# A change to a kernel

A Trainium2 kernel in raw Bass. Each change is traced through the code before it is run; then its result is given, and at the end why.

## The inputs

From the reference program:

~~~python
kernel_name = 'mk_conv_seq_d2_conv_nchw64_r2_2a6a9c'
~~~

The reference program's inputs, by name, type and shape:

~~~text
x: float32 [8, 32, 128, 128]
L0_conv_conv_w: float32 [72, 32]
L0_conv_bn_gamma: float32 [72]
L0_conv_bn_beta: float32 [72]
L0_conv_bn_mean: float32 [72]
L0_conv_bn_var: float32 [72]
L0_conv_lamb_l: float32 [32]
L0_conv_lamb_h: float32 [32]
L0_conv_inside_all: float32 [32, 1, 1]
L1_conv_w1: float32 [32, 32, 20, 20]
~~~

## The kernel

This version passes the check below. Parts that the changes do not touch are left out, as marked.

~~~python
from contextlib import ExitStack
import numpy as np
import concourse.bass as bass
from concourse import mybir
N, C, H = 8, 32, 128
MODES = 20
GROUPS, TAPS = 8, 9
J, Q, S = 4, 3, 2
PHI = 6
B10 = 10
SLOTS = 16
KINDS = 32
FRQ = S * PHI
PLANE = FRQ * B10
NINT, NCOL, NROW = 2 * PLANE, 2 * FRQ * 8, S * 2 * 4 * B10
NCOEF = NINT + NCOL + NROW
NT = TAPS + 2
NTG = GROUPS * TAPS
NLOG = NTG + 2
TERMS = 6
BLURRED = 4
NCOLS = N + N - BLURRED
GRP = PHI * B10
HALF = 33
NW = 2 * HALF
NF = MODES + 1
TRIPLES = 12
BPAD = 32
REACH = 4
O_TW = 0
O_LH = O_TW + 2 * NW
O_TURN = O_LH + 3 * H
NINV = O_TURN + S * Q * C
O_BT = 4 * PLANE
O_ONE = 0
O_M1 = O_ONE + 1
O_M2 = O_M1 + C
O_M3 = O_M2 + C
O_SEL = O_M3 + C
NTAP = O_SEL + 128
P_L, P_H, P_IN = 0, C, 2 * C
P_GAMMA = 3 * C
P_BETA, P_MEAN, P_VAR = P_GAMMA + 1, P_GAMMA + 2, P_GAMMA + 3
NPAR = P_GAMMA + 4
def frequency(s, j, q):
    a = min(Q * j + q, MODES // 2)
    return a if s == 0 else (MODES - a) % MODES
def column(s, b):
    return b if s == 0 else (MODES - b) % MODES
def channel(p):
    m, hs, g, k = p // 16, p // 8 % 2, p // 4 % 2, p % 4
    return 16 * m + 8 * hs + 2 * k + g
def gaussian():
    k = np.exp(-0.5 * np.arange(-REACH, REACH + 1, dtype=np.float32) ** 2)
    return (k / k.sum()).astype(np.float64)
def blur_matrix(n):
    k = gaussian()
    m = np.zeros((n, n))
    for o in range(n):
        for i in range(2 * REACH + 1):
            m[o, min(max(o + i - REACH, 0), n - 1)] += k[i]
    return m
def forward_tables():
    th = 2 * np.pi / H
# ... lines 65 to 70 left out
        for at in (0, 14):
# ... lines 72 to 96 left out
    for cl in range(4):
        ipar, jj = cl // 2, cl % 2
        for s in range(S):
# ... lines 100 to 106 left out
            for di in (-1, 0, 1):
                for dj in (-1, 0, 1):
                    t = (di + 1) * 3 + dj + 1
                    ang = al[:, None] * di + be[None] * dj
                    inner[cl, t, 0, s] = rho * (np.cos(ang) + np.sin(ang))
                    inner[cl, t, 1, s] = rho * (np.cos(ang) - np.sin(ang))
                    if dj:
                        r, sign = (0, 1) if dj < 0 else (1, -1)
                        for at, z in [(2 * r, np.exp(1j * al * di))] + (
                                [(4 + (0 if di < 0 else 2) + r, np.exp(0.5j * al * di))] if di else []):
                            plus, minus = z.real + z.imag, z.real - z.imag
                            cols[cl, t, 0, s, :, at], cols[cl, t, 1, s, :, at] = plus, -sign * minus
                            if at < 4:
                                cols[cl, t, 0, s, :, at + 1], cols[cl, t, 1, s, :, at + 1] = minus, sign * plus
                    if di:
                        r, sign = (0, 1) if di < 0 else (1, -1)
                        z = np.exp(1j * be * dj)
                        plus, minus = z.real + z.imag, z.real - z.imag
                        rows[cl, t, s, 0, r, 0], rows[cl, t, s, 0, r, 1] = plus, minus
                        rows[cl, t, s, 1, r, 0], rows[cl, t, s, 1, r, 1] = -sign * minus, sign * plus
            inner[cl, TAPS + 1, 0, s] = (al[:, None] == 0) & (be[None] == 0)
    for table in (inner, cols, rows):
        table[:, TAPS] = table[:, TAPS // 2]
    a_part = inner.reshape(4, NT, NINT)
    b_part = np.concatenate([cols.reshape(4, NT, NCOL), rows.reshape(4, NT, NROW)], 2)
    coef = np.concatenate([a_part, b_part[[1, 0, 3, 2]]], 2)
    basis = np.repeat(basis.reshape(4, 4 * PLANE), C, axis=0)
    basis = np.concatenate([basis, np.tile(blur_matrix(N).T.reshape(1, -1), (128, 1))], 1)
    return lt.reshape(H, 128), t2, coef, basis
def inverse_table():
    th = 2 * np.pi / H
    h = np.arange(H)
    kept = np.concatenate([np.arange(HALF), np.arange(H - HALF, H)])
    tw = np.zeros((2, 2, BPAD, H))
    for row in range(MODES + 1):
        b = row % MODES
        tw[0, 0, row], tw[0, 1, row] = np.cos(th * h * b), -np.sin(th * h * (b + 1))
        tw[1, 0, row], tw[1, 1, row] = -np.sin(th * h * b), -np.cos(th * h * (b + 1))
    rows = blur_matrix(H)
    tw = (tw.reshape(128, H) @ rows.T)[:, kept] * (0.5 / (H * H))
    tw[:, HALF] = 0
    lh = np.zeros((3, 128, H))
    for s in range(3):
        for a in range(MODES + 1):
            lh[s, s * NF + a] = rows @ np.cos(th * h * a)
            lh[s, 64 + s * NF + a] = rows @ np.sin(th * h * a)
    wide = np.zeros((128, NINV), np.float32)
    order = np.arange(C).reshape(C // 2, 2).T.reshape(-1)
    kinds = tw.reshape(2, 64, NW).transpose(1, 0, 2).reshape(64, 2 * NW)
    wide[:, O_TW:O_LH] = np.concatenate([kinds, kinds], 0)
    wide[:, O_LH:O_TURN] = lh.reshape(3, 128, H // 2, 2).transpose(1, 0, 3, 2).reshape(128, -1)
    for s in range(S):
        for q in range(Q):
            at = O_TURN + (s * Q + (q if s == 0 else Q - 1 - q)) * C
            wide[q * C:(q + 1) * C, at:at + C] = blur_matrix(C).T[:, order]
    return wide
def tap_table():
    t, g = np.arange(NTG) // GROUPS, np.arange(NTG) % GROUPS
    own = np.array([channel(p) // (C // GROUPS) for p in range(C)])
    table = np.zeros((NLOG, NTAP), np.float32)
    table[:, O_ONE] = 1
    table[:NTG, O_M1:O_M2] = g[:, None] == own[None]
    table[NTG, O_M2:O_M3] = 1
    table[NTG + 1, O_M3:O_SEL] = -1
# ... lines 171 to 176 left out
def hartley_conv_kernel(nc, x, lt_in, t2_in, coef_in, basis_in, inv_in, tap_in, params, conv_wt, mix_w, out):
    fp32 = mybir.dt.float32
    ALU = mybir.AluOpType
    ACT = mybir.ActivationFunctionType
    AX = mybir.AxisListType
    HC = C // 2
    def view(ap, *dims):
        return bass.AP(tensor=ap.tensor, offset=ap.offset, ap=[ap.ap[0], *[list(d) for d in dims]])
    ctx = ExitStack()
    with ctx:
        def sb(name, shape):
            return ctx.enter_context(nc.sbuf_tensor(name, shape, fp32))
        def sem(name):
            return ctx.enter_context(nc.semaphore(name))
        RING = 3
        x_ring = sb("x_ring", [H, RING, HC, 2, H])
        k_lt = sb("k_lt", [H, 128])
        k_t2 = sb("k_t2", [H, 4, S, 64])
# ... lines 195 to 197 left out
        k_tap = sb("k_tap", [NLOG, NTAP])
        par = sb("par", [NLOG, NPAR])
        conv_sb = sb("conv_sb", [C, NTG])
        w_sb = sb("w_sb", [128, S * GRP, C])
        y_sb = sb("y_sb", [128, 2, 4, HC, KINDS])
        data = sb("data", [128, 2, SLOTS, KINDS])
        bn = sb("bn", [NLOG, 8])
# ... lines 205 to 210 left out
        row_prod = sb("row_prod", [128, S, 2, 2, 2 * B10])
        row_half = sb("row_half", [128, S, 2, 2, B10])
        row_fn = sb("row_fn", [128, S, 2, B10])
        col_prod = sb("col_prod", [128, 2 * FRQ, 8])
        terms = sb("terms", [128, 2, PLANE, TERMS])
        xht = sb("xht", [128, 2, PLANE])
        spread = sb("spread", [128, N, PLANE])
        acc = sb("acc", [128, N, PLANE])
        eo = sb("eo", [128, GRP, 3, N])
        eo_raw = sb("eo_raw", [128, N - BLURRED, GRP, 3])
        idle = sb("idle", [128, 256])
        mixin = sb("mixin", [128, GRP, 3, 4, NCOLS])
        mixed = sb("mixed", [Q * C, 2, S, 2, NCOLS, BPAD])
        modes = sb("modes", [128, 2, (HC + 2) * NF + 1])
        cols = sb("cols", [128, 2, TRIPLES, NW])
        rows = x_ring
        ps = ctx.enter_context(nc.psum_tensor("ps", [128, 8, 512], fp32))
        lt_here, t2_here, taps_here, coef_here, inv_here = map(
            sem, ("lt_here", "t2_here", "taps_here", "coef_here", "inv_here"))
        weights_here = [sem(f"weights_here{i}") for i in range(2)]
        x_here = [[sem(f"x_here{u}_{hs}") for hs in range(2)] for u in range(RING)]
        idle_ready, setup, root_done, spreads_done = map(sem, ("idle_ready", "setup", "root_done", "spreads_done"))
        s1_done, y_done, s2_done, d_done = map(sem, ("s1_done", "y_done", "s2_done", "d_done"))
        logit_done, tanh_done, taps_done, sel_done, kb_done, coef_done = map(
            sem, ("logit_done", "tanh_done", "taps_done", "sel_done", "kb_done", "coef_done"))
        row_coef_done, row_step, row_done, col_step, terms_done, xht_done = map(
            sem, ("row_coef_done", "row_step", "row_done", "col_step", "terms_done", "xht_done"))
        spread_done, acc_done, eo_done = map(
            sem, ("spread_done", "acc_done", "eo_done"))
        raw_done = [sem(f"raw_done{i}") for i in range(N - BLURRED)]
        placed_pool = sem("placed_pool")
        zeroed, placed_act, placed_dve, mix_done, mixed_act, mixed_dve, shares_done = map(
            sem, ("zeroed", "placed_act", "placed_dve", "mix_done", "mixed_act", "mixed_dve", "shares_done"))
        gaps_zero, turned, modes_act, modes_dve, t_done, cols_act, cols_dve = map(
            sem, ("gaps_zero", "turned", "modes_act", "modes_dve", "t_done", "cols_act", "cols_dve"))
        f_done, rows_act, rows_dve = map(sem, ("f_done", "rows_act", "rows_dve"))
        out_done = [sem(f"out_done{i}") for i in range(2)]
        B_S2 = 4
        B_COEF = (6,) * (N - 1) + (2,)
        B_SELECT = (7,) * (N - 1) + (1,)
        LOGIT, SELECT, QFN = 16, 400, 256
        B_TURN, B_T, B_F, B_MIX = 1, 3, (5, 6, 7), 4
        def inv(offset, *dims):
            return view(k_inv[:, offset:offset + 1], *dims)
        block = ctx.enter_context(nc.Block())
        CHUNKS = [(s, r, 6 if s == 0 else 5) for s in range(3) for r in range(2)]
        PLACED = (1, 1, 2, 2, 3, 3)
        ROUND = 3
        SHARES = {n: sum(1 if n else 2 for m in range(BLURRED, N) if blur_matrix(N)[n, m]) for n in range(N)}
        def shares_until(n):
            return sum(SHARES[i] for i in range(n + 1))
        @block.sync
        def _(sp):
            by_pair = x.rearrange("n (k g) h w -> n k (g h w)", g=2).rearrange("n k (q e) -> n q k e", e=2 * H)
            def load(n, hs):
                u = n % RING
                if n >= RING:
                    sp.wait_ge(s1_done, (n - RING) * 2 + hs + 1)
                for m in range(2):
                    k = slice(8 * m + 4 * hs, 8 * m + 4 * hs + 4)
                    sp.dma_start(x_ring[:, u, k, :, :].rearrange("q k r w -> q k (r w)"),
                                 by_pair[n, :, k, :]).then_inc(x_here[u][hs], 16)
            sp.dma_start(k_lt[:, :], lt_in).then_inc(lt_here, 16)
            load(0, 0)
            load(0, 1)
            sp.dma_start(par[:, :], params).then_inc(taps_here, 16)
            sp.dma_start(conv_sb[:, :], conv_wt).then_inc(taps_here, 16)
            sp.dma_start(k_tap[:, :], tap_in).then_inc(taps_here, 16)
            sp.dma_start(k_t2[:, :, :, :].rearrange("p a s k -> p (a s k)"), t2_in).then_inc(t2_here, 16)
            load(1, 0)
            load(1, 1)
            load(2, 0)
            for quad in range(4):
                sp.dma_start(k_coef[32 * quad:32 * quad + NT, :], coef_in[quad]).then_inc(coef_here, 16)
            sp.dma_start(k_basis[:, :], basis_in).then_inc(coef_here, 16)
            load(2, 1)
            for n in range(3, N):
                for hs in range(2):
                    load(n, hs)
            part = S * GRP // 2
            for i in range(2):
                cut = slice(i * part, (i + 1) * part)
                sp.dma_start(w_sb[:, cut, :], mix_w[:, cut, :]).then_inc(weights_here[i], 16)
            sp.dma_start(k_inv[:, :], inv_in).then_inc(inv_here, 16)
            out_pair = out.rearrange("n (k g) h w -> n k (g h w)", g=2).rearrange("n k (q e) -> n q k e", e=2 * H)
            for n in range(N):
                u = n % 2
                for s in range(3):
                    sp.wait_ge(rows_act, n * ROUND + PLACED[2 * s])
                    sp.wait_ge(rows_dve, n * ROUND + PLACED[2 * s])
                    sp.dma_start(out_pair[n, :, s:HC:3, :],
                                 rows[:, u, s:HC:3, :, :].rearrange("q k r w -> q k (r w)")
                                 ).then_inc(out_done[u], 16)
            for u in range(2):
                sp.wait_ge(out_done[u], 48 * (N // 2))
        @block.tensor
        def _(pe):
            mm = nc.tensor.matmul
            def keep_busy(count, bank=0):
                for _ in range(count):
                    mm(ps[:, bank, 0:256], idle[:, 0:128], idle[:, :], start=True, stop=True)
            def stage1(n, hs, r):
# ... lines 313 to 322 left out
                if r == 1:
                    last.then_inc(s1_done, 1)
            def stage2(n):
                u = n % 2
# ... lines 327 to 332 left out
                for s in range(S):
                    for wb in range(4):
                        for ipar in range(2):
                            for m in range(2):
                                at = 16 * ipar + 8 * s
                                last = mm(view(ps[64 * ipar:64 * ipar + 64, B_S2 + m, 8 * s:8 * s + 1], (32, HC), (1, 8)),
                                          k_t2[64 * m:64 * m + 64, wb, s, :],
                                          y_sb[64 * m:64 * m + 64, u, wb, :, at:at + 8],
                                          start=(wb == 0), stop=(wb == 3))
                last.then_inc(s2_done, 1)
            def logits(n):
                if n == 0:
                    pe.wait_ge(taps_here, 48)
                pe.wait_ge(d_done, n + 1)
                mm(ps[0:NTG, B_S2, LOGIT:LOGIT + 1], conv_sb[:, :], data[0:C, n % 2, 2, 0:1],
                   start=True, stop=True).then_inc(logit_done, 1)
            def select(n):
                pe.wait_ge(taps_done, n + 1)
                if 1 <= n < N - 1:
                    pe.wait_ge(terms_done, n)
                    pe.wait_ge(row_coef_done, n)
                mm(ps[:, B_SELECT[n], SELECT:SELECT + C], k_tap[:, O_SEL:], taps_by_c[:, :],
                   start=True, stop=True).then_inc(sel_done, 1)
            def coefficients(n):
                if n == 0:
                    pe.wait_ge(coef_here, 80)
                pe.wait_ge(kb_done, n + 1)
                for cl in range(4):
                    mm(ps[32 * cl:32 * cl + 32, B_COEF[n], 0:NINT], kb[32 * cl:32 * cl + NT, :],
                       k_coef[32 * cl:32 * cl + NT, 0:NINT], start=True, stop=True)
                for cl in range(4):
                    r = 32 * (cl ^ 1)
                    last = mm(ps[32 * cl:32 * cl + 32, B_COEF[n] + 1, 0:NCOL + NROW], kb[r:r + NT, :],
                              k_coef[r:r + NT, NINT:], start=True, stop=True)
                last.then_inc(coef_done, 1)
            pe.wait_ge(idle_ready, 1)
            keep_busy(4)
            pe.wait_ge(lt_here, 16)
            for n in range(N):
# ... lines 372 to 383 left out
                if n >= 1:
                    logits(n - 1)
            keep_busy(1)
            select(N - 2)
            stage2(N - 1)
# ... lines 389 to 391 left out
            coefficients(N - 1)
            keep_busy(5)
            pe.wait_ge(inv_here, 16)
            pe.wait_ge(terms_done, N)
            keep_busy(4)
            for half in weights_here:
                pe.wait_ge(half, 16)
            pe.wait_ge(zeroed, 1)
            pe.wait_ge(placed_act, 1)
            pe.wait_ge(placed_dve, 1)
            pe.wait_ge(placed_pool, 3)
            for hi in range(2):
                for bh in range(2):
                    for b in range(5 * bh, 5 * bh + 5):
                        for q in range(Q):
                            at = (b % 5) * 8 * NCOLS
                            grp = (hi * Q + q) * B10 + b
                            for s in range(S):
                                last = mm(ps[q * C:(q + 1) * C, B_MIX + 2 * hi + bh, at:at + 8 * NCOLS],
                                          w_sb[:, s * GRP + grp, :], mixin[:, grp, 1 - s:3 - s, :, :],
                                          start=(s == 0), stop=(s == 1))
                    last.then_inc(mix_done, 1)
            def turn(n):
                if n >= 2:
                    pe.wait_ge(modes_act, n - 1)
                    pe.wait_ge(modes_dve, n - 1)
                if n and SHARES[n]:
                    pe.wait_ge(shares_done, shares_until(n))
                for j in (0, 2, 1, 3):
                    if n == 0 and j < 2:
                        pe.wait_ge(mixed_act, j + 1)
                        pe.wait_ge(mixed_dve, j + 1)
                        if SHARES[0]:
                            pe.wait_ge(shares_done, j + 1)
                    for s in range(S):
                        here = [q for q in range(Q) if (Q * j + q <= MODES // 2 if s == 0
                                                        else 0 < Q * j + q < MODES // 2)]
                        a = Q * j + here[0] if s == 0 else MODES - (Q * j + here[-1])
                        first = here[0] if s == 0 else Q - 1 - here[-1]
                        size = len(here) * HC
                        for quad in range(4):
                            slot = a + quad % 2
                            at = O_TURN + (s * Q + first) * C + quad // 2 * HC
                            last = mm(ps[32 * quad:32 * quad + 32, B_TURN + n % 2, slot * HC:slot * HC + size],
                                      mixed[:, j % 2, s, j // 2, n, :],
                                      view(k_inv[0:Q * C, at:at + 1], (C, len(here)), (1, HC)),
                                      start=True, stop=True)
                last.then_inc(turned, 1)
            def await_modes(n):
                pe.wait_ge(modes_act, n + 1)
                pe.wait_ge(modes_dve, n + 1)
                if n >= 1:
                    pe.wait_ge(cols_act, n)
                    pe.wait_ge(cols_dve, n)
            def to_columns(n, u):
                for t in range(TRIPLES // 2):
                    first = 3 * t * NF
                    for half in range(2):
                        part = slice(64 * half, 64 * half + 64)
                        for kind in range(2):
                            at = O_TW + kind * NW
                            last = mm(ps[64 * kind:64 * kind + 64, B_T + half, t * NW:(t + 1) * NW],
                                      modes[part, u, first:first + 64], k_inv[part, at:at + NW],
                                      start=True, stop=True)
                        if t == TRIPLES // 2 - 1:
                            last.then_inc(t_done, 1)
            def to_rows(n, u, part, next_columns=False):
                if part == 0:
                    pe.wait_ge(cols_act, n + 1)
                    pe.wait_ge(cols_dve, n + 1)
                for k in range(3 * part, 3 * part + 3):
                    s, r, nt = CHUNKS[k]
                    if k >= 3:
                        pe.wait_ge(rows_dve if k % 2 == 0 else rows_act, n * ROUND + PLACED[k - 3])
                    elif n >= 1:
                        pe.wait_ge(rows_dve if k % 2 == 0 else rows_act, (n - 1) * ROUND + PLACED[k + 3])
                    if k == 2 and next_columns:
                        await_modes(n + 1)
                    for g in range(2):
                        last = mm(ps[64 * g:64 * g + 64, B_F[k % 3], 0:nt * NW],
                                  inv(O_LH + s * H + r * H // 2, (1, H // 2)),
                                  cols[:, u, 6 * g:6 * g + nt, :], start=True, stop=True)
                    last.then_inc(f_done, 1)
            pe.wait_ge(gaps_zero, 1)
            turn(0)
            keep_busy(1)
            await_modes(0)
            to_columns(0, 0)
            keep_busy(1)
            for n in range(N):
                if n == 0:
                    to_rows(0, 0, 0)
                    turn(1)
                    await_modes(1)
                else:
                    to_rows(n, n % 2, 0, next_columns=n + 1 < N)
                if n + 1 < N:
                    to_columns(n + 1, (n + 1) % 2)
                if n + 2 < N:
                    turn(n + 2)
                to_rows(n, n % 2, 1)
        def place_modes(copy, half, n):
            part = slice(64 * half, 64 * half + 64)
            return copy(view(modes[part, n % 2, 0:1], (NF, HC), (1, NF)),
                        view(ps[part, B_TURN + n % 2, 0:1], (1, HC), (HC, NF)))
        def place_rows(copy, k, u):
            s, r, nt = CHUNKS[k]
            return copy(view(rows[:, u, s, r, 0:1], (3 * 2 * H, nt), (H - HALF, 2), (1, HALF)),
                        view(ps[:, B_F[k % 3], 0:1], (NW, nt), (HALF, 2), (1, HALF)))
        def unmix(copy, hi, bh):
            for par in range(2):
                at = 5 * bh if par == 0 else MODES - 5 * bh
                step = 1 if par == 0 else -1
                last = copy(view(mixed[:, hi, par, 0, 0, at:at + 1], (BPAD, 2 * NCOLS), (step * B10, 2), (step, 5)),
                            view(ps[0:Q * C, B_MIX + 2 * hi + bh, 4 * NCOLS * par:4 * NCOLS * par + 1],
                                 (1, 2 * NCOLS), (2 * NCOLS, 2), (8 * NCOLS, 5)))
            return last
        def beside(cl):
            return cl % 2 * 2 + cl // 2
        def place_blurred(copy, cl):
            part = slice(C * cl, C * cl + C)
            return copy(view(mixin[part, 0, 0, beside(cl), 0:1], (4 * NCOLS, 3 * GRP), (1, N)),
                        view(eo[part, 0, 0, 0:1], (N, 3 * GRP), (1, N)))
        def make_raw(tt, n):
            i, u = n - BLURRED, n % 2
            plus, minus = xht[:, u, 0:GRP], xht[:, u, GRP:]
            tt(eo_raw[:, i, :, 0], plus, minus, ALU.subtract).then_inc(raw_done[i], 1)
            tt(eo_raw[:, i, :, 1], plus, minus, ALU.add).then_inc(raw_done[i], 1)
            tt(eo_raw[:, i, :, 2], minus, plus, ALU.subtract).then_inc(raw_done[i], 1)
        def place_raw(copy, i, cl):
            part = slice(C * cl, C * cl + C)
            return copy(view(mixin[part, 0, 0, beside(cl), N + i:N + i + 1], (4 * NCOLS, 3 * GRP)),
                        view(eo_raw[part, i, 0, 0:1], (1, 3 * GRP)))
        @block.scalar
        def _(act):
            def spread_taps(n):
                act.wait_ge(logit_done, n + 1)
                act.wait_ge(tanh_done, n + 1)
                nc.scalar.activation(tanh_sb[0:NTG, :], ps[0:NTG, B_S2, LOGIT:LOGIT + 1], ACT.Tanh,
                                     bias=bn[0:NTG, 1:2], scale=bn[0:NTG, 0:1]).then_inc(tanh_done, 1)
                act.wait_ge(tanh_done, n + 2)
                nc.scalar.mul(taps_by_c[:, :], spreads[:, :], tanh_sb[:, 0:1]).then_inc(taps_done, 1)
            def keep_kb(n):
                act.wait_ge(sel_done, n + 1)
                nc.scalar.copy(kb[:, :], ps[:, B_SELECT[n], SELECT:SELECT + C]).then_inc(kb_done, 1)
            def keep_row_coef(n):
                act.wait_ge(coef_done, n + 1)
                if n >= 1:
                    act.wait_ge(row_step, 3 * n - 2)
                nc.scalar.copy(row_coef[:, :], ps[:, B_COEF[n] + 1, NCOL:NCOL + NROW]).then_inc(row_coef_done, 1)
            act.wait_ge(setup, 1)
            nc.scalar.activation(bn[:, 3:4], bn[:, 2:3], ACT.Sqrt).then_inc(root_done, 1)
            nc.scalar.activation(bn[:, 7:8], bn[:, 2:3], ACT.Tanh)
            act.wait_ge(taps_here, 48)
            nc.scalar.copy(tanh_sb[:, :], k_tap[:, O_ONE:O_ONE + 1]).then_inc(tanh_done, 1)
            act.wait_ge(spreads_done, 2)
            for n in range(1, N + 1):
                if n >= 2:
                    keep_kb(n - 2)
                    if n == N:
                        place_blurred(nc.scalar.copy, 1)
                        place_blurred(nc.scalar.copy, 2)
                    keep_row_coef(n - 2)
                if n == N - 1:
                    act.wait_ge(eo_done, 3)
                    act.wait_ge(zeroed, 1)
                    place_blurred(nc.scalar.copy, 0)
                spread_taps(n - 1)
            keep_kb(N - 1)
            act.wait_ge(raw_done[0], 3)
            place_raw(nc.scalar.copy, 0, 0)
            keep_row_coef(N - 1)
            place_raw(nc.scalar.copy, 0, 1)
            for i, classes in ((1, (0, 1)), (2, (0, 1)), (3, (0,))):
                act.wait_ge(raw_done[i], 3)
                for cl in classes:
                    last = place_raw(nc.scalar.copy, i, cl)
            last.then_inc(placed_act, 1)
            for i in range(2):
                act.wait_ge(mix_done, 2 * i + 1)
                unmix(nc.scalar.copy, i, 0).then_inc(mixed_act, 1)
            def modes_step(n, u):
                act.wait_ge(turned, n + 1)
                if n >= 2:
                    act.wait_ge(t_done, n * 2 - 2)
                place_modes(nc.scalar.copy, 0, n).then_inc(modes_act, 1)
            def cols_step(n, u):
                act.wait_ge(t_done, n * 2 + 1)
                nc.scalar.copy(cols[:, u, 0:6, :], ps[:, B_T, 0:6 * NW]).then_inc(cols_act, 1)
            def rows_step(n, chunks):
                if n == 0 and chunks[0] < 3:
                    act.wait_ge(zeroed, 2)
                if n >= 2 and chunks[0] < 3:
                    act.wait_ge(out_done[n % 2], n // 2 * 48)
                for k in chunks:
                    act.wait_ge(f_done, n * 6 + k + 1)
                    place_rows(nc.scalar.copy, k, n % 2).then_inc(rows_act, 1)
            modes_step(0, 0)
            cols_step(0, 0)
            for n in range(N):
                rows_step(n, (0, 2))
                if n == 0:
                    modes_step(1, 1)
                if n + 1 < N:
                    cols_step(n + 1, (n + 1) % 2)
                if n + 2 < N:
                    modes_step(n + 2, n % 2)
                rows_step(n, (4,))
        @block.vector
        def _(dve):
            tt, tr, stt = nc.vector.tensor_tensor, nc.vector.tensor_reduce, nc.vector.scalar_tensor_tensor
            nc.vector.memset(idle[:, :], 0.5).then_inc(idle_ready, 1)
            def setup_taps():
                dve.wait_ge(taps_here, 48)
                nc.vector.tensor_scalar(bn[:, 2:3], par[:, P_VAR:P_VAR + 1], 1e-5, None, ALU.add).then_inc(setup, 1)
                nc.vector.tensor_scalar(gain[:, 0, :], par[:, P_IN:P_IN + C], 1.0, None, ALU.add)
                nc.vector.tensor_scalar(gain[:, 1, :], par[:, P_H:P_H + C], 1.0, None, ALU.add)
                tt(gain[:, 2, :], par[:, P_IN:P_IN + C], par[:, P_L:P_L + C], ALU.mult).then_inc(setup, 1)
                dve.wait_ge(setup, 2)
                tt(gain[:, 3, :], gain[:, 0, :], par[:, P_L:P_L + C], ALU.mult)
                tt(gain[:, 4, :], gain[:, 1, :], k_tap[:, O_M2:O_M3], ALU.mult)
                tt(gain[:, 5, :], gain[:, 2, :], k_tap[:, O_M3:O_SEL], ALU.mult).then_inc(setup, 1)
# ... lines 614 to 618 left out
                dve.wait_ge(root_done, 1)
                nc.vector.reciprocal(bn[:, 4:5], bn[:, 3:4]).then_inc(setup, 1)
                dve.wait_ge(setup, 5)
                tt(bn[:, 5:6], bn[:, 4:5], par[:, P_GAMMA:P_GAMMA + 1], ALU.mult).then_inc(setup, 1)
                dve.wait_ge(setup, 6)
                tt(bn[:, 6:7], bn[:, 5:6], par[:, P_MEAN:P_MEAN + 1], ALU.mult)
                nc.vector.tensor_scalar(bn[:, 0:1], bn[:, 5:6], 1.0 / (H * H), None, ALU.mult).then_inc(setup, 1)
                dve.wait_ge(setup, 7)
                tt(bn[:, 1:2], par[:, P_BETA:P_BETA + 1], bn[:, 6:7], ALU.subtract).then_inc(spreads_done, 1)
            def turn_rows(n, hs):
                dve.wait_ge(s1_done, 2 * n + hs + 1)
                if n >= 2:
                    dve.wait_ge(s2_done, n - 1)
                nc.vector.transpose(view(y_sb[:, n % 2, 0, 8 * hs, 0:1], (KINDS, 8), (KINDS * HC, 4), (1, 32)),
                                    view(ps[:, 2 * hs, 0:1], (1, 1024))).then_inc(y_done, 1)
            def turn_columns(n):
                dve.wait_ge(s2_done, n + 1)
                if n >= 2:
                    dve.wait_ge(row_step, 3 * (n - 2) + 1)
                nc.vector.transpose(data[:, n % 2, :, :].rearrange("p a k -> p (a k)"),
                                    view(ps[:, B_S2, 0:1], (1, SLOTS), (32, C))).then_inc(d_done, 1)
            def products(n):
                u = n % 2
# ... lines 642 to 657 left out
            def total(n):
                dve.wait_ge(terms_done, n + 1)
                dve.wait_ge(row_done, n + 1)
                if n == 2:
                    dve.wait_ge(acc_done, 1)
                elif 2 < n < BLURRED + 2:
                    dve.wait_ge(spread_done, n - 2)
                elif n >= BLURRED + 2:
                    dve.wait_ge(raw_done[n - BLURRED - 2], 3)
                tr(xht[:, n % 2, :], terms[:, n % 2, :, :], AX.X, ALU.add).then_inc(xht_done, 1)
            turn_rows(0, 0)
# ... lines 669 to 680 left out
            dve.wait_ge(zeroed, 1)
            place_blurred(nc.vector.tensor_copy, 3)
            turn_columns(N - 1)
            products(N - 2)
            products(N - 1)
            total(N - 2)
            total(N - 1)
            dve.wait_ge(xht_done, N)
            make_raw(tt, N - 1)
            dve.wait_ge(raw_done[3], 3)
            for cl in (1, 2, 3):
                last = place_raw(nc.vector.tensor_copy, 3, cl)
            last.then_inc(placed_dve, 1)
            for quad in range(4):
                slot = NF - 1 if quad % 2 == 0 else 0
                last = nc.vector.memset(view(ps[32 * quad:32 * quad + 32, B_TURN, slot * HC:slot * HC + 1],
                                             (512, 2), (1, HC)), 0.0)
            last.then_inc(gaps_zero, 1)
            weight = blur_matrix(N)
            def shares(n, his=None):
                first = his or 0
                done = shares_until(n - 1) + first
                for m in range(BLURRED, N):
                    if weight[n, m]:
                        if done == first:
                            dve.wait_ge(mixed_act, 1 + (his != 0))
                            dve.wait_ge(mixed_dve, 1 + (his != 0))
                        if done > shares_until(n - 1) + first:
                            dve.wait_ge(shares_done, done)
                        used = ((BPAD * NCOLS, 8 if his is None else 4), (1, NF))
                        there = view(mixed[:, first, 0, 0, n, 0:1], *used)
                        more = view(mixed[:, first, 0, 0, N + m - BLURRED, 0:1], *used)
                        stt(there, more, float(weight[n, m]), there,
                            op0=ALU.mult, op1=ALU.add).then_inc(shares_done, 1)
                        done += 1
            def modes_step(n, u):
                dve.wait_ge(turned, n + 1)
                if n >= 2:
                    dve.wait_ge(t_done, n * 2 - 2)
                place_modes(nc.vector.tensor_copy, 1, n).then_inc(modes_dve, 1)
            def cols_step(n, u):
                dve.wait_ge(t_done, n * 2 + 2)
                nc.vector.tensor_copy(cols[:, u, 6:TRIPLES, :],
                                      ps[:, B_T + 1, 0:(TRIPLES - 6) * NW]).then_inc(cols_dve, 1)
            def rows_step(n, chunks):
                if n == 0 and chunks[0] < 3:
                    dve.wait_ge(zeroed, 2)
                if n >= 2 and chunks[0] < 3:
                    dve.wait_ge(out_done[n % 2], n // 2 * 48)
                for k in chunks:
                    dve.wait_ge(f_done, n * 6 + k + 1)
                    place_rows(nc.vector.tensor_copy, k, n % 2).then_inc(rows_dve, 1)
            for i in range(2):
                dve.wait_ge(mix_done, 2 * i + 2)
                unmix(nc.vector.tensor_copy, i, 1).then_inc(mixed_dve, 1)
                if SHARES[0]:
                    shares(0, i)
            shares(1)
            modes_step(0, 0)
            cols_step(0, 0)
            shares(2)
            for n in range(N):
                rows_step(n, (1,))
                if n == 0:
                    modes_step(1, 1)
                if n + 1 < N:
                    cols_step(n + 1, (n + 1) % 2)
                if n + 2 < N:
                    modes_step(n + 2, n % 2)
                rows_step(n, (3, 5))
                if n + 3 < N:
                    shares(n + 3)
        @block.gpsimd
        def _(pool):
            tt = nc.gpsimd.tensor_tensor
            nc.gpsimd.memset(mixin[:, :, :, :, :], 0.0)
            nc.gpsimd.memset(mixed[:, :, :, :, :, :], 0.0)
            nc.gpsimd.memset(modes[:, :, :], 0.0).then_inc(zeroed, 1)
            def border_rows(n):
                u = n % 2
                pool.wait_ge(row_coef_done, n + 1)
                if n >= 2:
                    pool.wait_ge(xht_done, n - 1)
                for s in range(S):
                    at = 0 if s == 0 else 14
                    last = tt(view(row_prod[:, s, 0, 0, 0:1], (4 * B10, 2), (2 * B10, 2), (1, 2 * B10)),
                              view(data[:, u, at, 0:1], (0, 2), (KINDS, 2), (1, 2 * B10)),
                              view(row_coef[:, s * 8 * B10:s * 8 * B10 + 1], (4 * B10, 2), (2 * B10, 2), (1, 2 * B10)), ALU.mult)
                last.then_inc(row_step, 1)
                pool.wait_ge(row_step, 3 * n + 1)
                tt(view(row_half[:, 0, 0, 0, 0:1], (2 * B10, 4), (1, 2 * B10)),
                   view(row_prod[:, 0, 0, 0, 0:1], (4 * B10, 4), (1, 2 * B10)),
                   view(row_prod[:, 0, 0, 1, 0:1], (4 * B10, 4), (1, 2 * B10)), ALU.add).then_inc(row_step, 1)
                pool.wait_ge(row_step, 3 * n + 2)
                tt(view(row_fn[:, 0, 0, 0:1], (B10, 4), (1, B10)), view(row_half[:, 0, 0, 0, 0:1], (2 * B10, 4), (1, B10)),
                   view(row_half[:, 0, 0, 1, 0:1], (2 * B10, 4), (1, B10)), ALU.add).then_inc(row_step, 1)
                pool.wait_ge(row_step, 3 * n + 3)
                for s in range(S):
                    last = tt(view(terms[:, u, s * GRP, 4:5], (1, 2), (TERMS * B10, PHI), (TERMS, B10)),
                              view(k_basis[:, 2 * PLANE + s * GRP:2 * PLANE + s * GRP + 1], (PLANE, 2), (B10, PHI), (1, B10)),
                              view(row_fn[:, s, 0, 0:1], (B10, 2), (0, PHI), (1, B10)), ALU.mult)
                last.then_inc(row_done, 1)
            def blur(n):
                lo, hi = max(n - REACH, 0), min(n + REACH, N - 1) + 1
                pool.wait_ge(xht_done, n + 1)
                src = view(xht[:, n % 2, 0:1], (0, hi - lo), (1, PLANE))
                weight = view(k_basis[:, O_BT + n * N + lo:O_BT + n * N + lo + 1], (1, hi - lo), (0, PLANE))
                if n == 0:
                    pool.wait_ge(coef_here, 80)
                    tt(acc[:, lo:hi, :], src, weight, ALU.mult).then_inc(acc_done, 1)
                    return
                pool.wait_ge(acc_done, n)
                tt(spread[:, lo:hi, :], src, weight, ALU.mult).then_inc(spread_done, 1)
                pool.wait_ge(spread_done, n)
                tt(acc[:, lo:hi, :], acc[:, lo:hi, :], spread[:, lo:hi, :], ALU.add).then_inc(acc_done, 1)
            def planes():
                pool.wait_ge(acc_done, BLURRED)
                plus = view(acc[:, 0, 0:1], (PLANE, N), (1, GRP))
                minus = view(acc[:, 0, GRP:GRP + 1], (PLANE, N), (1, GRP))
                for plane, (a, b, op) in enumerate(((plus, minus, ALU.subtract), (plus, minus, ALU.add),
                                                    (minus, plus, ALU.subtract))):
                    tt(view(eo[:, 0, plane, 0:1], (1, N), (3 * N, GRP)), a, b, op).then_inc(eo_done, 1)
            def raw(n, classes):
                pool.wait_ge(xht_done, n + 1)
                make_raw(tt, n)
                pool.wait_ge(raw_done[n - BLURRED], 3)
                for cl in classes:
                    last = place_raw(nc.gpsimd.tensor_copy, n - BLURRED, cl)
                last.then_inc(placed_pool, 1)
                pool.wait_ge(placed_pool, n - BLURRED + 1)
            nc.gpsimd.memset(acc[:, REACH + 1:, :], 0.0)
            for n in range(N):
# ... lines 813 to 821 left out
            pool.wait_ge(s1_done, 2 * N)
            nc.gpsimd.memset(view(rows[:, 0, 0, 0, HALF:HALF + 1], (H, 2 * C), (1, H - 2 * HALF)), 0.0).then_inc(zeroed, 1)
def kernel(**inputs):
    import concourse.bacc as bacc
# ... lines 826 to 839 left out
    def per_channel(a):
        return np.broadcast_to(np.asarray(a).reshape(1, C)[:, order], (NLOG, C))
    def per_tap(a):
        a = np.asarray(a).reshape(GROUPS, TAPS).T.reshape(NTG, 1)
        return np.concatenate([a, a[:2]], 0)
# ... lines 845 to 861 left out
    args = [nc.dram_tensor(k, a.shape, mybir.dt.from_np(a.dtype), kind="ExternalInput").ap()
            for k, a in arrays.items()]
    out = nc.dram_tensor("out", (N, C, H, H), mybir.dt.float32, kind="ExternalOutput").ap()
# ... lines 865 to 868 left out
~~~

## The check

Each version is built for the chip and then run in the instruction-level simulator with its race detector on. The run must end, and the outputs must be finite and agree with the reference within bounds. A version can fail by a data race, a semaphore race, a deadlock, NaN or inf, wrong values, a read of memory that it has not written, or a refusal by the build. The simulator fills memory that was never written with NaN and refuses most reads of bytes that still belong to an earlier tile.

## Change 1, to the kernel above

~~~diff
--- before.py
+++ after.py
@@ -26,6 +26,7 @@
 NF = MODES + 1
 TRIPLES = 12
 BPAD = 32
+ROW0 = BPAD - NF
 REACH = 4
 O_TW = 0
 O_LH = O_TW + 2 * NW
@@ -140,8 +141,8 @@
     tw = np.zeros((2, 2, BPAD, H))
     for row in range(MODES + 1):
         b = row % MODES
-        tw[0, 0, row], tw[0, 1, row] = np.cos(th * h * b), -np.sin(th * h * (b + 1))
-        tw[1, 0, row], tw[1, 1, row] = -np.sin(th * h * b), -np.cos(th * h * (b + 1))
+        tw[0, 0, ROW0 + row], tw[0, 1, row] = np.cos(th * h * b), -np.sin(th * h * (b + 1))
+        tw[1, 0, ROW0 + row], tw[1, 1, row] = -np.sin(th * h * b), -np.cos(th * h * (b + 1))
     rows = blur_matrix(H)
     tw = (tw.reshape(128, H) @ rows.T)[:, kept] * (0.5 / (H * H))
     tw[:, HALF] = 0
@@ -220,7 +221,7 @@
         eo_raw = sb("eo_raw", [128, N - BLURRED, GRP, 3])
         idle = sb("idle", [128, 256])
         mixin = sb("mixin", [128, GRP, 3, 4, NCOLS])
-        mixed = sb("mixed", [Q * C, 2, S, 2, NCOLS, BPAD])
+        mixed = sb("mixed", [Q * C, 2, S, 2, NCOLS, 2 * BPAD])
         modes = sb("modes", [128, 2, (HC + 2) * NF + 1])
         cols = sb("cols", [128, 2, TRIPLES, NW])
         rows = x_ring
@@ -241,8 +242,8 @@
         placed_pool = sem("placed_pool")
         zeroed, placed_act, placed_dve, mix_done, mixed_act, mixed_dve, shares_done = map(
             sem, ("zeroed", "placed_act", "placed_dve", "mix_done", "mixed_act", "mixed_dve", "shares_done"))
-        gaps_zero, turned, modes_act, modes_dve, t_done, cols_act, cols_dve = map(
-            sem, ("gaps_zero", "turned", "modes_act", "modes_dve", "t_done", "cols_act", "cols_dve"))
+        turned, modes_act, modes_dve, t_done, cols_act, cols_dve = map(
+            sem, ("turned", "modes_act", "modes_dve", "t_done", "cols_act", "cols_dve"))
         f_done, rows_act, rows_dve = map(sem, ("f_done", "rows_act", "rows_dve"))
         out_done = [sem(f"out_done{i}") for i in range(2)]
         B_S2 = 4
@@ -413,8 +414,8 @@
                     last.then_inc(mix_done, 1)
             def turn(n):
                 if n >= 2:
-                    pe.wait_ge(modes_act, n - 1)
-                    pe.wait_ge(modes_dve, n - 1)
+                    pe.wait_ge(modes_act, 2 * n - 2)
+                    pe.wait_ge(modes_dve, 2 * n - 2)
                 if n and SHARES[n]:
                     pe.wait_ge(shares_done, shares_until(n))
                 for j in (0, 2, 1, 3):
@@ -429,17 +430,16 @@
                         a = Q * j + here[0] if s == 0 else MODES - (Q * j + here[-1])
                         first = here[0] if s == 0 else Q - 1 - here[-1]
                         size = len(here) * HC
-                        for quad in range(4):
-                            slot = a + quad % 2
-                            at = O_TURN + (s * Q + first) * C + quad // 2 * HC
-                            last = mm(ps[32 * quad:32 * quad + 32, B_TURN + n % 2, slot * HC:slot * HC + size],
+                        for half in range(2):
+                            at = O_TURN + (s * Q + first) * C + half * HC
+                            last = mm(ps[64 * half:64 * half + 64, B_TURN + n % 2, a * HC:a * HC + size],
                                       mixed[:, j % 2, s, j // 2, n, :],
                                       view(k_inv[0:Q * C, at:at + 1], (C, len(here)), (1, HC)),
                                       start=True, stop=True)
                 last.then_inc(turned, 1)
             def await_modes(n):
-                pe.wait_ge(modes_act, n + 1)
-                pe.wait_ge(modes_dve, n + 1)
+                pe.wait_ge(modes_act, 2 * n + 2)
+                pe.wait_ge(modes_dve, 2 * n + 2)
                 if n >= 1:
                     pe.wait_ge(cols_act, n)
                     pe.wait_ge(cols_dve, n)
@@ -472,28 +472,21 @@
                                   inv(O_LH + s * H + r * H // 2, (1, H // 2)),
                                   cols[:, u, 6 * g:6 * g + nt, :], start=True, stop=True)
                     last.then_inc(f_done, 1)
-            pe.wait_ge(gaps_zero, 1)
             turn(0)
-            keep_busy(1)
+            turn(1)
             await_modes(0)
             to_columns(0, 0)
-            keep_busy(1)
             for n in range(N):
-                if n == 0:
-                    to_rows(0, 0, 0)
-                    turn(1)
-                    await_modes(1)
-                else:
-                    to_rows(n, n % 2, 0, next_columns=n + 1 < N)
+                to_rows(n, n % 2, 0, next_columns=n + 1 < N)
                 if n + 1 < N:
                     to_columns(n + 1, (n + 1) % 2)
                 if n + 2 < N:
                     turn(n + 2)
                 to_rows(n, n % 2, 1)
-        def place_modes(copy, half, n):
-            part = slice(64 * half, 64 * half + 64)
-            return copy(view(modes[part, n % 2, 0:1], (NF, HC), (1, NF)),
-                        view(ps[part, B_TURN + n % 2, 0:1], (1, HC), (HC, NF)))
+        def place_modes(copy, quad, n):
+            part, shift = slice(32 * quad, 32 * quad + 32), quad % 2
+            return copy(view(modes[part, n % 2, shift:shift + 1], (NF, HC), (1, MODES)),
+                        view(ps[part, B_TURN + n % 2, 0:1], (1, HC), (HC, MODES)))
         def place_rows(copy, k, u):
             s, r, nt = CHUNKS[k]
             return copy(view(rows[:, u, s, r, 0:1], (3 * 2 * H, nt), (H - HALF, 2), (1, HALF)),
@@ -502,9 +495,9 @@
             for par in range(2):
                 at = 5 * bh if par == 0 else MODES - 5 * bh
                 step = 1 if par == 0 else -1
-                last = copy(view(mixed[:, hi, par, 0, 0, at:at + 1], (BPAD, 2 * NCOLS), (step * B10, 2), (step, 5)),
+                last = copy(view(mixed[:, hi, par, 0, 0, ROW0 + at:ROW0 + at + 1], (2 * BPAD, 2 * NCOLS), (NF, 2), (step * B10, 2), (step, 5)),
                             view(ps[0:Q * C, B_MIX + 2 * hi + bh, 4 * NCOLS * par:4 * NCOLS * par + 1],
-                                 (1, 2 * NCOLS), (2 * NCOLS, 2), (8 * NCOLS, 5)))
+                                 (1, 2 * NCOLS), (0, 2), (2 * NCOLS, 2), (8 * NCOLS, 5)))
             return last
         def beside(cl):
             return cl % 2 * 2 + cl // 2
@@ -574,7 +567,8 @@
                 act.wait_ge(turned, n + 1)
                 if n >= 2:
                     act.wait_ge(t_done, n * 2 - 2)
-                place_modes(nc.scalar.copy, 0, n).then_inc(modes_act, 1)
+                for quad in range(2):
+                    place_modes(nc.scalar.copy, quad, n).then_inc(modes_act, 1)
             def cols_step(n, u):
                 act.wait_ge(t_done, n * 2 + 1)
                 nc.scalar.copy(cols[:, u, 0:6, :], ps[:, B_T, 0:6 * NW]).then_inc(cols_act, 1)
@@ -588,10 +582,9 @@
                     place_rows(nc.scalar.copy, k, n % 2).then_inc(rows_act, 1)
             modes_step(0, 0)
             cols_step(0, 0)
+            modes_step(1, 1)
             for n in range(N):
                 rows_step(n, (0, 2))
-                if n == 0:
-                    modes_step(1, 1)
                 if n + 1 < N:
                     cols_step(n + 1, (n + 1) % 2)
                 if n + 2 < N:
@@ -691,11 +684,6 @@
             for cl in (1, 2, 3):
                 last = place_raw(nc.vector.tensor_copy, 3, cl)
             last.then_inc(placed_dve, 1)
-            for quad in range(4):
-                slot = NF - 1 if quad % 2 == 0 else 0
-                last = nc.vector.memset(view(ps[32 * quad:32 * quad + 32, B_TURN, slot * HC:slot * HC + 1],
-                                             (512, 2), (1, HC)), 0.0)
-            last.then_inc(gaps_zero, 1)
             weight = blur_matrix(N)
             def shares(n, his=None):
                 first = his or 0
@@ -707,9 +695,9 @@
                             dve.wait_ge(mixed_dve, 1 + (his != 0))
                         if done > shares_until(n - 1) + first:
                             dve.wait_ge(shares_done, done)
-                        used = ((BPAD * NCOLS, 8 if his is None else 4), (1, NF))
-                        there = view(mixed[:, first, 0, 0, n, 0:1], *used)
-                        more = view(mixed[:, first, 0, 0, N + m - BLURRED, 0:1], *used)
+                        used = ((2 * BPAD * NCOLS, 8 if his is None else 4), (1, 2 * NF))
+                        there = view(mixed[:, first, 0, 0, n, ROW0:ROW0 + 1], *used)
+                        more = view(mixed[:, first, 0, 0, N + m - BLURRED, ROW0:ROW0 + 1], *used)
                         stt(there, more, float(weight[n, m]), there,
                             op0=ALU.mult, op1=ALU.add).then_inc(shares_done, 1)
                         done += 1
@@ -717,7 +705,8 @@
                 dve.wait_ge(turned, n + 1)
                 if n >= 2:
                     dve.wait_ge(t_done, n * 2 - 2)
-                place_modes(nc.vector.tensor_copy, 1, n).then_inc(modes_dve, 1)
+                for quad in range(2, 4):
+                    place_modes(nc.vector.tensor_copy, quad, n).then_inc(modes_dve, 1)
             def cols_step(n, u):
                 dve.wait_ge(t_done, n * 2 + 2)
                 nc.vector.tensor_copy(cols[:, u, 6:TRIPLES, :],
@@ -739,10 +728,9 @@
             modes_step(0, 0)
             cols_step(0, 0)
             shares(2)
+            modes_step(1, 1)
             for n in range(N):
                 rows_step(n, (1,))
-                if n == 0:
-                    modes_step(1, 1)
                 if n + 1 < N:
                     cols_step(n + 1, (n + 1) % 2)
                 if n + 2 < N:
~~~

### Trace

1. The hunks, in the diff's order.
   - `ROW0 = BPAD - NF` = 32 - 21 = 11. `tw[0, 0]` and `tw[1, 0]` start at row 11; the `[.., 1]` tables stay at row 0.
   - `mixed` grows its last dim from 32 to 64.
   - `gaps_zero` is removed, with its PE wait and the DVE memsets of banks 1 and 2.
   - `turn` waits for `2 * n - 2`. It issues two matmuls of 64 output partitions in place of four of 32, both at slot `a`.
   - `await_modes` waits for `2 * n + 2`.
   - PE runs `turn(1)` right after `turn(0)`; two `keep_busy` calls go.
   - `place_modes` works per quad, with `shift = quad % 2` and MODES = 20 slots.
   - `unmix` writes each value twice, NF apart, with one more AP dim.
   - ACT and DVE `modes_step` increment twice; `modes_step(1, 1)` moves ahead of the loop.
   - `shares` covers `2 * NF` = 42 columns from `ROW0`.

2. Row layout. For par 0, bh 0, `unmix` starts at 11 and writes 11..15 and 21..25; the copy at +21 writes 32..36 and 42..46. With bh 1, rows 0..19 are complete. For par 1, `at` = 20 and then 15 with negative steps, giving rows 20..1. The highest index is 11 + 20 + 21 = 52, below 64. The lowest for par 1 is 11 + 1 = 12. The first copy occupies 11..31 and the second 32..52, so they do not overlap. Columns 0..10 and 53..63, row 20 of s=0 and row 0 of s=1 come from Pool's memset of the whole `mixed`, ordered by PE's `zeroed` wait before the mix.

3. Do the tables match? Output partition p of a half is mixed column p. Quad 0 therefore holds rows at 11..31, which `tw[.., 0, ROW0 + row]` matches. Quad 1 holds rows at 0..20, which `tw[.., 1, row]` matches. Reshape to 64 puts the second table at 32. The other rows of `tw` are zero, multiplying finite zeros. The values agree with the former layout.

4. Slots. Formerly odd quads were written at `a + 1`. Now all are written at `a`, and the copy shifts: even quads fill modes slots 0..19 and odd ones 1..20. The matmuls cover s=0 slots 0..10 and s=1 slots 11..19. The read `(HC, MODES)` takes PSUM words 0..319, all written. Formerly slot 20 of even quads and slot 0 of odd quads were zero through the PSUM memset. Now nobody writes those places in `modes` after `nc.gpsimd.memset(modes[:, :, :], 0.0)`. PE, ACT and DVE all waited on `zeroed` earlier. The removed memset is replaced by that.

5. Bounds in `modes`: k = 15, shift 1 ends at 1 + 315 + 19 = 335, within 336. `to_columns` with t = 5 reads 315..378 of 379, and its tail is still zero.

6. Semaphores. Each image adds 2 to `modes_act` and 2 to `modes_dve`. `await_modes(0)` needs 2, `await_modes(1)` needs 4 and the last needs 16. `turn(2)` needs 2, which is image 0 copied out of bank 1; `turn(7)` needs 12, image 5. Each semaphore has one incrementing engine. For `modes` reuse, `t_done` ≥ 2n - 2 means `to_columns(n-2)` is complete. `t_done` counts are unchanged.

7. Could the earlier `turn(1)` stall? It waits on `shares_until(1)`. DVE issues `shares(0, 0)`, `shares(0, 1)` and `shares(1)` before `modes_step(0, 0)`, needing only the mix and the unmix copies. PE then reaches `await_modes(0)` with `turned` = 2. ACT runs modes 0, cols 0, modes 1, rows. PE in `to_rows(0, 0, 0, True)` waits at k = 2 for modes ≥ 4 and cols ≥ 1, all issued before either engine's first rows wait. `turn(2)` needs `shares(2)`, issued before the loop; `turn(3)` needs `shares(3)`, issued at the end of DVE's trip 0. There is no cycle.

8. PSUM banks without `gaps_zero`. `turn(0)` writes bank 1, last read by ACT's `keep_kb(N-1)`. That read precedes `placed_act`, and `coefficients` also needed its `kb_done`. `turn(1)` writes bank 2, where the last `inner` coefficients sat. `products` is partly left out, but DVE is strict FIFO, and PE waits on both `terms_done` ≥ N and `placed_dve` before the mix. Bank 3 is read by `keep_row_coef`, before `placed_act`. While PE writes bank 2, ACT and DVE read bank 1, in different halves. By the Trainium skill's PSUM page, different banks or different quadrants do not collide.

9. `turn(1)` reads every part of `mixed` at n = 1. `turn(0)` earlier on PE waited for both `mixed_act` and `mixed_dve` ≥ 2. `shares(1)` writes only n = 1, before the count PE awaits. `shares` with stride 64·12 = 768 and count 8 covers 2·2·2 blocks; columns 11..52 are all initialised, so both copies get the blur. PE reads column n only after its shares.

10. Operand rules. Outputs start at partitions 0 and 64 with 64 stationary columns; K = 96 on both operands. The per-quad copies start at 0, 32, 64 and 96. `unmix` now has four free dims after the partition: 24, 2, 2, 5, with a zero step on the source. Does ACT's copy or `tensor_copy` take four? Other ACT copies printed use at most three. The Trainium skill's SBUF page names the operand encoding a 4-D tensor layout of step and count pairs, with partitions carried separately, which allows four. It gives no per-instruction layout for ACTIVATE, so this remains the open point. Both sides count 480 elements in the same order: column, copy, half, b.

11. Space. `mixed` grows by 8·12·32·4 = 12,288 B. The named tensors, with the left-out ones inferred from their uses, come to about 193,000 B, some 188 KiB against about 208 KiB. It fits.

12. Forecast. Layout, counts, bank order and zero fill all close. The riskiest new access is the odd-quad copy with `shift` 1, whose untouched slot is covered by the memset of `modes` and `zeroed`. The fourth free dim in `unmix` is the residual danger, and would be a refusal by the build. The printed lines favour a correct run.

Verdict before the run: it passes the check (chance of passing: 66 in 100).

### Result

The version passed the check. It also gave the right result on a Trainium2 chip.

## Why change 1 passed

A near version was refused by the build:

~~~text
AssertionError: scalar_tensor_tensor: in0 lowers to [[6144, 96], [768, 4], [32, 2], [1, 21]], which has 3 free dimensions of more than one element; the compiler back end takes at most two besides the partition dimension (contiguous dimensions merge: slice or rearrange the operand so that they do, or issue one scalar_tensor_tensor per outer index) (the compiler back end: "ScalarTensorTensor instruction requires 2D or 3D inputs")
  line 852, in kernel: hartley_conv_kernel(nc, *args, out)
  line 592, in hartley_conv_kernel: @block.vector
  line 725, in _: shares(0, i)
  line 700, in shares: stt(there, more, float(weight[n, m]), there,
~~~

From that version to this one (the hunks that bear on the fault; 2 others are left out):

~~~diff
--- before.py
+++ after.py
@@ -27,4 +27,5 @@
 TRIPLES = 12
 BPAD = 32
+ROW0 = BPAD - NF
 REACH = 4
 O_TW = 0
@@ -141,6 +142,6 @@
     for row in range(MODES + 1):
         b = row % MODES
-        tw[0, 0, row], tw[0, 1, row] = np.cos(th * h * b), -np.sin(th * h * (b + 1))
-        tw[1, 0, row], tw[1, 1, row] = -np.sin(th * h * b), -np.cos(th * h * (b + 1))
+        tw[0, 0, ROW0 + row], tw[0, 1, row] = np.cos(th * h * b), -np.sin(th * h * (b + 1))
+        tw[1, 0, ROW0 + row], tw[1, 1, row] = -np.sin(th * h * b), -np.cos(th * h * (b + 1))
     rows = blur_matrix(H)
     tw = (tw.reshape(128, H) @ rows.T)[:, kept] * (0.5 / (H * H))
@@ -221,5 +222,5 @@
         idle = sb("idle", [128, 256])
         mixin = sb("mixin", [128, GRP, 3, 4, NCOLS])
-        mixed = sb("mixed", [Q * C, 2, S, 2, NCOLS, 2, BPAD])
+        mixed = sb("mixed", [Q * C, 2, S, 2, NCOLS, 2 * BPAD])
         modes = sb("modes", [128, 2, (HC + 2) * NF + 1])
         cols = sb("cols", [128, 2, TRIPLES, NW])
@@ -495,5 +496,5 @@
                 at = 5 * bh if par == 0 else MODES - 5 * bh
                 step = 1 if par == 0 else -1
-                last = copy(view(mixed[:, hi, par, 0, 0, 0, at:at + 1], (2 * BPAD, 2 * NCOLS), (BPAD, 2), (step * B10, 2), (step, 5)),
+                last = copy(view(mixed[:, hi, par, 0, 0, ROW0 + at:ROW0 + at + 1], (2 * BPAD, 2 * NCOLS), (NF, 2), (step * B10, 2), (step, 5)),
                             view(ps[0:Q * C, B_MIX + 2 * hi + bh, 4 * NCOLS * par:4 * NCOLS * par + 1],
                                  (1, 2 * NCOLS), (0, 2), (2 * NCOLS, 2), (8 * NCOLS, 5)))
@@ -695,7 +696,7 @@
                         if done > shares_until(n - 1) + first:
                             dve.wait_ge(shares_done, done)
-                        used = ((2 * BPAD * NCOLS, 8 if his is None else 4), (BPAD, 2), (1, NF))
-                        there = view(mixed[:, first, 0, 0, n, 0, 0:1], *used)
-                        more = view(mixed[:, first, 0, 0, N + m - BLURRED, 0, 0:1], *used)
+                        used = ((2 * BPAD * NCOLS, 8 if his is None else 4), (1, 2 * NF))
+                        there = view(mixed[:, first, 0, 0, n, ROW0:ROW0 + 1], *used)
+                        more = view(mixed[:, first, 0, 0, N + m - BLURRED, ROW0:ROW0 + 1], *used)
                         stt(there, more, float(weight[n, m]), there,
                             op0=ALU.mult, op1=ALU.add).then_inc(shares_done, 1)
~~~

The change duplicates each mode row so that one matmul fills 64 output partitions, and `shares` must then blur both copies. The easiest break is the operand shape of `stt`. In the near version, `used = ((2 * BPAD * NCOLS, 8 if his is None else 4), (BPAD, 2), (1, NF))` gave the message's `[768, 4], [32, 2], [1, 21]`: copies of 21 columns set 32 apart do not merge, which makes three free dimensions. The rule comes from the message: at most two besides the partition dimension for `scalar_tensor_tensor`.

Here `ROW0 = BPAD - NF` is 11. The first copy fills 11..31 and the second starts at 11 + 21 = 32, so the copies touch. `used = ((2 * BPAD * NCOLS, 8 if his is None else 4), (1, 2 * NF))` then gives [768, 4 or 8] and [1, 42], two free dimensions over columns 11..52.

The values stay right because `tw[0, 0, ROW0 + row]` and `tw[1, 0, ROW0 + row]` move with the first copy, while the second table still begins at 32. The slots that `place_modes` no longer writes keep the zeros of `nc.gpsimd.memset(modes[:, :, :], 0.0)`, ordered by `zeroed`.

The trace in hindsight. Steps 2 and 3 (layout and tables), 4 (zero slots) and 6 to 9 (counts and order) carry the forecast, and their numbers recount. Step 9 formed the `shares` pattern, stride 768 and columns 11..52, but tested only coverage. Step 10 asked about dimension limits for `unmix` and not for `stt`, where the near version broke, so the decisive reason for `ROW0` was missed. The result settles step 10's doubt: four free dims in `unmix` build on ACT and DVE. Step 8 rested partly on the left-out `products`, and step 11 on sizes inferred for left-out tensors.

To carry over. When a buffer gains a duplicated block, count the unmerged free dimensions of every instruction that walks it, `scalar_tensor_tensor` against the builder's two. If the blocks are packed to merge, check that the tables read against them move by the same offset.
